# A change to a kernel

A Trainium2 kernel in raw Bass. Each change is traced through the code before it is run; then its result is given, and at the end why.

## The inputs

From the reference program:

~~~python
kernel_name = 'mk_gnn_preln_d4_gnn_r32_9dc3d6'
~~~

The reference program's inputs, by name, type and shape:

~~~text
x: float32 [3125, 128]
src: int32 [50000]
dst: int32 [50000]
edge_attr_256: float32 [50000, 256]
edge_weight: float32 [50000]
edge_weight1: float32 [50000, 1]
L0_gnn_W1: float32 [128, 128]
L0_gnn_Wt1: float32 [1, 128]
L0_gnn_a_src1: float32 [1, 8, 16]
L0_gnn_a_trg1: float32 [1, 8, 16]
L0_gnn_a_tp1: float32 [1, 8, 16]
L0_gnn_b1: float32 [128]
L0_gnn_Wskip1: float32 [128, 128]
L0_gnn_W2: float32 [128, 128]
L0_gnn_Wt2: float32 [1, 128]
L0_gnn_a_src2: float32 [1, 1, 128]
L0_gnn_a_trg2: float32 [1, 1, 128]
L0_gnn_a_tp2: float32 [1, 1, 128]
L0_gnn_b2: float32 [128]
L1_gnn_Ws: float32 [3, 128, 128]
L1_gnn_bs: float32 [3, 128]
L1_gnn_bn_gamma: float32 [512]
L1_gnn_bn_beta: float32 [512]
L1_gnn_Wout: float32 [512, 128]
L1_gnn_bout: float32 [128]
L2_gnn_W: float32 [256, 128]
L2_gnn_b: float32 [128]
L3_gnn_W_mix: float32 [128, 128]
L3_gnn_log_scale: float32 []
L3_gnn_filter_w: float32 []
L3_gnn_filter_b: float32 []
~~~

## The kernel

This version passes the check below. Parts that the changes do not touch are left out, as marked.

~~~python
import concourse.bass as bass
from concourse import mybir
from contextlib import ExitStack
dt = mybir.dt
F32, I32, BF16 = dt.float32, dt.int32, dt.bfloat16
ALU = mybir.AluOpType
ACT = mybir.ActivationFunctionType
AX = mybir.AxisListType
P = 128
N, E, F = 3125, 50000, 128
NT = -(-N // P)
NP = NT * P
LAST = N - (NT - 1) * P
G = 4
GS = G * P
U = 8
NG = -(-((E + NT * (P - 1)) // P) // (G * U)) * U
T = NG * G
TR = [(t, min(P, T - t)) for t in range(0, T, P)]
# ... lines 20 to 54 left out
    def sb(self, name, shape, d=F32):
        return self.ctx.enter_context(self.nc.sbuf_tensor(f"{self.name}_{name}", shape, d))
# ... lines 57 to 67 left out
        block = ph.block()
# ... lines 69 to 85 left out
HOLD = {"pairs": 8, "source": 6, "norm": 6}
# ... lines 87 to 89 left out
class AttrFetch:
    def __init__(self, nc, C, ph, a, kind, first):
        self.nc, self.C, self.kind, self.first = nc, C, kind, first
# ... lines 93 to 96 left out
    def gather(self, pool, k):
        n = self.first + k
        side, slot, turn = "DS"[n // NG], k % HOLD[self.kind], k // HOLD[self.kind]
# ... lines 100 to 125 left out
class Sorter:
    def __init__(self, nc, ph, C, side, ncol, rec, ntile, count, rec_dram):
        self.nc, self.C, self.ncol = nc, C, ncol
        self.rec, self.ntile, self.count, self.rec_dram = rec, ntile, count, rec_dram
        def sb(name, shape, d=F32):
            return ph.sb(name + side, shape, d)
# ... lines 132 to 148 left out
        self.p_w = [ph.ps(f"p_w{side}{q}", [P, 512]) for q in range(2)]
# ... lines 150 to 153 left out
        (self.chain, self.oh_made, self.ranked, self.taken, self.addr_ready, self.low_ready, self.counted,
         self.pad_stored, self.pads, self.rec_loaded, self.r_ready) = (ph.sem(x + side) for x in names.split())
        self.scattered = [ph.sem(f"scattered{side}{u}") for u in range(AHEAD)]
# ... lines 157 to 183 left out
    def rank(self, V, dve):
# ... lines 185 to 187 left out
        for b in range(NT):
# ... lines 189 to 191 left out
            nc.vector.tensor_tensor(self.tmp[:], self.cum[:, 0:n], self.p_w[b % 2][:, 0:n], ALU.add).then_inc(self.taken, 1)
# ... lines 193 to 209 left out
        V.stt(self.slot[:], self.slot[:], float(T), self.tmp[:], ALU.mult, ALU.add)
# ... lines 211 to 227 left out
    def prefixes(self, pe):
        nc, n = self.nc, self.ncol
        for b in range(NT):
# ... lines 231 to 233 left out
            nc.tensor.matmul(self.p_w[b % 2][:, 0:n], self.C.before16[:], self.ohb[:, b, :], start=True, stop=True)
            nc.tensor.matmul(self.p_t[b % 2][:, 0:n], self.C.ones16[:], self.ohb[:, b, :], start=True, stop=True).then_inc(self.ranked, 1)
    def count_nodes(self, pe):
        nc = self.nc
        for i in range(self.blocks):
            pe.wait_ge(self.low_ready, i + 1)
            for k in range(min(CB, self.ncol - i * CB)):
                c = i * CB + k
                last = nc.tensor.matmul(self.p_cnt[:], self.low[:, i % 2, k, :], self.ohb[:, :, c],
                                        start=(c == 0), stop=(c == self.ncol - 1))
            last.then_inc(self.counted, 1)
def sort_by_target(nc, C, a, rec, ntile, count, rec_dram):
    with Phase(nc, "sortD") as ph:
        j = Sorter(nc, ph, C, "D", CC, rec, ntile, count, rec_dram)
        keyi = ph.sb("keyi", [P, CC], I32)
        otheri = ph.sb("otheri", [P, CC], I32)
        w1f = ph.sb("w1f", [P, CC])
# ... lines 251 to 257 stand in the diff
        @block.sync
        def _(sp):
            sp.wait_ge(filled, 1)
            for to, frm in ((keyi, a["dst"]), (otheri, a["src"]), (w1f, a["edge_weight1"]), (wf, a["edge_weight"])):
                sp.dma_start(to[:, 0:EC], frm[0:EC * P].rearrange("(p c) -> p c", p=P)).then_inc(loaded, 16)
                sp.dma_start(to[0:ER, EC:EC + 1], frm[EC * P:E].unsqueeze(1)).then_inc(loaded, 16)
            j.pads_out(sp)
            sp.wait_ge(blanked, 1)
# ... lines 266 to 270 left out
            for k, (t, n) in enumerate(TR):
                sp.dma_start(C.loc["D"][t:t + n, :], loct[0:n, k, :]).then_inc(loc_stored, 16)
            sp.wait_ge(loc_stored, 16 * len(TR))
        @block.gpsimd
        def _(pool):
            nc.gpsimd.iota(C.tile_iota[:], [[1, T]], base=0, channel_multiplier=0,
# ... lines 277 to 288 left out
        def _(dve):
# ... lines 290 to 307 left out
            for k, (t, n) in enumerate(TR):
                last = nc.vector.tensor_copy(loct[0:n, k, :], p_tr[0:n, k, :])
            last.then_inc(tr_done, 1)
        @block.tensor
        def _(pe):
            j.prefixes(pe)
            j.count_nodes(pe)
            pe.wait_ge(j.rec_loaded, 16)
            for k, (t, n) in enumerate(TR):
                last = nc.tensor.transpose(p_tr[0:n, k, :], j.rec[:, t:t + n, 1], C.ident[:])
            last.then_inc(tr_ready, 1)
def sort_by_source(nc, C, rec, ntile, count, rec_dram):
    with Phase(nc, "sortS") as ph:
        j = Sorter(nc, ph, C, "S", T, rec, ntile, count, rec_dram)
        recd = C.rec["D"]
        block = ph.block()
        @block.sync
        def _(sp):
            j.pads_out(sp)
            j.records_in(sp)
            sp.wait_ge(j.rec_loaded, 16)
        @block.gpsimd
        def _(pool):
            j.scatter(pool, 1)
        @block.vector
        def _(dve):
# ... lines 334 to 343 left out
            V.link(nc.vector.tensor_copy(j.tmp[:], C.nt["D"][:]))
# ... lines 345 to 353 left out
        def _(pe):
            j.prefixes(pe)
            j.count_nodes(pe)
def list_items(nc, C, rec, key_src, key_dst, key_keep, places):
    with Phase(nc, "items") as top:
        loc_t = top.sb("loc_t", [P, 4, P], BF16)
        dl_t = top.sb("dl_t", [P, 4, P], BF16)
        dt_t = top.sb("dt_t", [P, 4, P], BF16)
# ... lines 362 to 368 stand in the diff
            loc = ph.sb("loc", [P, T])
            ntf = ph.sb("ntf", [P, T])
            real = ph.sb("real", [P, T])
            di = ph.sb("di", [P, 2, T], I32)
            p_tr = [ph.ps(f"p_tr{q}", [P, 4, P]) for q in range(4)]
            chain, prepared, turned, taken, loc_stored = (
                ph.sem(x) for x in ("chain", "prepared", "turned", "taken", "loc_stored"))
            block = ph.block()
            @block.sync
            def _(sp):
                sp.wait_ge(taken, 1)
                for k, (t, m) in enumerate(TR):
                    sp.dma_start(C.loc["S"][t:t + m, :], loct[0:m, k, :]).then_inc(loc_stored, 16)
                sp.wait_ge(loc_stored, 16 * len(TR))
            @block.vector
            def _(dve):
                V = Vector(nc, dve, chain)
                V.link(nc.vector.tensor_copy(C.index["S"], rec[:, :, 4].bitcast(I32)))
# ... lines 387 to 393 left out
                V.ts(loc[:], rec[:, :, 1], 1.0, ALU.add)
                V.link(nc.vector.tensor_copy(ntf[:], C.nt["S"][:]))
# ... lines 396 to 400 left out
                for k, (t, m) in enumerate(TR):
                    V.ts(loct[0:m, k, :], p_tr[0][0:m, k, :], -1.0, ALU.add)
# ... lines 403 to 410 left out
            def _(pe):
                pe.wait_ge(prepared, 1)
                for q, s in enumerate((loc, dlf, dtf, ntf)):
                    for k, (t, m) in enumerate(TR):
                        last = nc.tensor.transpose(p_tr[q][0:m, k, :], s[:, t:t + m], C.ident[:])
                last.then_inc(turned, 1)
        with Phase(nc, "itemsb") as ph:
# ... lines 418 to 538 left out
            def _(pe):
# ... lines 540 to 542 left out
                def pick_out(q, stands):
                    for half in range(2):
                        for m, s in enumerate(stands):
                            for k in range(4):
                                last = nc.tensor.matmul(p_q[q][:, half, :], s[:, k, :],
# ... lines 548 to 559 left out
def count_pairs(nc, C, a, key_src, key_dst, key_keep, places):
    OH, KB = 4, 8
    with Phase(nc, "pairs") as ph:
# ... lines 563 to 569 left out
        block = ph.block()
# ... lines 571 to 613 left out
        def _(dve):
            nc.vector.memset(blk[:, KB - 1], 0.0).then_inc(opened, 1)
            for g in range(NG_ITEMS):
                if g >= OH:
                    dve.wait_ge(summed[LANES // 2 - 1], g - OH + 1)
                for s, keys in enumerate((key_src, key_dst, key_keep)):
                    for q in range(LANES):
                        k = q * NG_ITEMS + g
                        last = nc.vector.tensor_scalar(oh[:, g % OH, s, q, :], C.iota16[:], keys[:, k:k + 1], None, ALU.is_equal)
                last.then_inc(matched, 1)
        @block.tensor
        def _(pe):
            pe.wait_ge(opened, 1)
            for g in range(NG_ITEMS):
                pe.wait_ge(matched, g + 1)
                for q in range(LANES):
# ... lines 630 to 635 left out
                    last = nc.tensor.matmul(at[:, P:2 * P], dst, src, start=False, stop=True)
                    if q % 2:
                        last.then_inc(summed[q // 2], 1)
# ... lines 639 to 649 left out
def behind(i, u, d):
    return (i + (u + d) // U if (u + d) // U else i), (u + d) % U
def nth(i, u, per=1):
    return i * (U * per) + (u + 1) * per
def tiles(i, u):
    return bass.ds(i * (U * G) + u * G, G)
def gather_groups(nc, pool, ring, indexed, table, rows, gathered, used):
    def issue(i, u):
        wait_apart(pool, indexed, nth(i, u))
# ... lines 659 to 663 left out
    with pool.Fori(1, NG // U) as i:
        for u in range(U):
            wait_apart(pool, used, nth(i - 1, u))
            issue(i, u)
def index_ring(nc, act, rows, ring, indexed):
    def index(i, u):
        nc.scalar.copy(ring[:, u, :], rows[:, tiles(i, u)]).then_inc(indexed, 1)
    return index
def load_key_rows(sp, loc, rowb, loaded, used):
    def issue(i, u):
        keys = loc[tiles(i, u), :].rearrange("t p -> (t p)").partition_broadcast(P)
        sp.dma_start(rowb[:, u, :], keys).then_inc(loaded[u], 16)
    for u in range(U):
        issue(0, u)
    with sp.Fori(1, NG // U) as i:
        for u in range(U):
            sp.wait_ge(used, nth(i - 1, u))
            issue(i, u)
NODE_TILE_LOADS = [0]
def node_tiles(eng, C, side, i, u):
    NODE_TILE_LOADS[0] += 1
    regs = [eng.alloc_register(f"node_tile{NODE_TILE_LOADS[0]}_{s}") for s in range(G)]
    eng.load(regs, C.nt[side][0:1, tiles(i, u)])
    return [eng.snap(r, donate=True, min_val=0, max_val=NT - 1) for r in regs]
# ... lines 688 to 690 left out
def turns(eng, step):
    for u in range(U):
        step(0, u, before=u)
    with eng.Fori(1, NG // U - 1) as i:
        for u in range(U):
            step(i, u)
    for u in range(U):
        step(NG // U - 1, u, left=U - 1 - u)
def tile_sums(nc, at, oh, rows):
    for k in range(G):
        last = nc.tensor.matmul(at(k), oh[:, k, :], rows[:, k, :], start=True, stop=True)
    return last
def sum_pass(nc, C, name, side, table, acc, squares=False, weights=None):
    W = 2 * F if squares else F
    with Phase(nc, name) as ph:
# ... lines 706 to 709 left out
        indexed, oh_ready, raw_ready, acc_done, acc_set, squared = (
            ph.sem(x) for x in ("indexed", "oh_ready", "raw_ready", "acc_done", "acc_set", "squared"))
        gathered = [ph.sem(f"gathered{u}") for u in range(U)]
        block = ph.block()
        @block.gpsimd
        def _(pool):
            gather_groups(nc, pool, ring, indexed, table, lambda u, k: g[:, u, k, 0:F], gathered, acc_done)
        @block.scalar
        def _(act):
            index = index_ring(nc, act, C.rec[side][:, :, 0].bitcast(I32), ring, indexed)
            def step(i, u, before=U, left=U):
                act.wait_ge(gathered[u], i * (16 * G) + 16 * G)
                if squares:
                    nc.scalar.activation(g[:, u, :, F:W], g[:, u, :, 0:F], ACT.Square).then_inc(squared, 1)
            for u in range(U):
                index(0, u)
            with act.Fori(0, NG // U - 1) as i:
                for u in range(U):
                    step(i, u)
                    index(i + 1, u)
            if squares:
                for u in range(U):
                    step(NG // U - 1, u)
        @block.vector
        def _(dve):
            nc.vector.memset(acc[:], 0.0).then_inc(acc_set, 1)
            def build(i, u):
                if weights is None:
                    one_hot(nc, C, side, oh[:, u], i, u).then_inc(oh_ready, 1)
                    return
                one_hot(nc, C, side, oh[:, u], i, u).then_inc(raw_ready, 1)
                dve.wait_ge(raw_ready, nth(i, u))
                w = weights[:, tiles(i, u)].unsqueeze(2).to_broadcast([P, G, P])
                nc.vector.tensor_tensor(oh[:, u], oh[:, u], w, ALU.mult).then_inc(oh_ready, 1)
            def step(i, u, before=U, left=U):
                if left:
                    build(*behind(i, u, 1))
                nt = node_tiles(dve, C, side, i, u)
                dve.wait_ge(acc_done, nth(i, u))
                for s in range(G):
                    dve.wait_ge(acc_set, nth(i, u, G) - G + 1 + s)
                    here = acc[:, bass.ds(nt[s], 1), :].squeeze(1)
                    nc.vector.tensor_tensor(here, here, ps[u][:, s, 0:W], ALU.add).then_inc(acc_set, 1)
            build(0, 0)
            turns(dve, step)
        @block.tensor
        def _(pe):
            with pe.Fori(0, NG // U) as i:
                for u in range(U):
                    pe.wait_ge(oh_ready, nth(i, u))
                    pe.wait_ge(gathered[u], i * (16 * G) + 16 * G)
                    if squares:
                        pe.wait_ge(squared, nth(i, u))
                    tile_sums(nc, lambda k: ps[u][:, k, 0:W], oh[:, u], g[:, u]).then_inc(acc_done, 1)
def gat_pass(nc, C, name, table, H, strg3, stp, acc, negm):
    W, D = F + H, F // H
    with Phase(nc, name) as ph:
        g = ph.sb("g", [P, U, G, W])
# ... lines 768 to 774 stand in the diff
        rrun = ph.sb("rrun", [P, 1])
        m1 = ph.sb("m1", [1, 1])
        nm = ph.sb("nm", [P, U])
        f = ph.sb("f", [P, U])
        ps = [ph.ps(f"ps{u % 2}", [P, G, 256]) for u in range(2)] * (U // 2)
        p_st = ph.ps("p_st", [P, 512])
        p_t = ph.ps("p_t", [P, P])
        p_m = ph.ps("p_m", [P, 1])
        names = ("indexed oht_ready oh_ready chain strg_done max_ready turned m1_ready spread negm_ready ex_ready "
                 "f_ready msg_ready acc_done acc_set")
        (indexed, oht_ready, oh_ready, chain, strg_done, max_ready, turned, m1_ready, spread, negm_ready, ex_ready,
         f_ready, msg_ready, acc_done, acc_set) = (ph.sem(x) for x in names.split())
        gathered = [ph.sem(f"gathered{u}") for u in range(U)]
        rows_loaded = [ph.sem(f"rows_loaded{u}") for u in range(U)]
        block = ph.block()
        @block.gpsimd
        def _(pool):
            gather_groups(nc, pool, ring, indexed, table, lambda u, k: g[:, u, k, :], gathered, msg_ready)
        @block.sync
        def _(sp):
            load_key_rows(sp, C.loc["D"], rowb, rows_loaded, oht_ready)
        @block.vector
        def _(dve):
# ... lines 798 to 800 left out
            nc.vector.memset(acc[:], 0.0).then_inc(acc_set, 1)
            dve.wait_ge(acc_set, 1)
            def turn_keys(i, u):
                dve.wait_ge(rows_loaded[u], i * 16 + 16)
                nc.vector.tensor_scalar(oht[:, u], rowb[:, u], C.iota_col[:], None, ALU.is_equal).then_inc(oht_ready, 1)
            def score(i, u):
                link = Chain(dve, chain, nth(i, u, LINKS) - LINKS)
                dve.wait_ge(gathered[u], i * (16 * G) + 16 * G)
                dve.wait_ge(strg_done, nth(i, u))
# ... lines 810 to 816 left out
            def greatest(i, u):
                dve.wait_ge(turned, nth(i, u))
                nc.vector.tensor_reduce(m1[:], p_t[0:1, :], AX.X, ALU.max).then_inc(m1_ready, 1)
            def take_greatest(i, u):
                dve.wait_ge(spread, nth(i, u))
                nc.vector.tensor_scalar(nm[:, u:u + 1], p_m[:], -1.0, None, ALU.mult).then_inc(negm_ready, 1)
            def add(i, u, nt, s):
                if s == 0:
                    dve.wait_ge(acc_done, nth(i, u))
                    dve.wait_ge(f_ready, nth(i, u))
                dve.wait_ge(acc_set, nth(i, u, G) - G + 1 + s)
                here = acc[:, bass.ds(nt[s], 1), :].squeeze(1)
# ... lines 829 to 832 left out
                put.then_inc(acc_set, 1)
            def match_keys(i, u):
                one_hot(nc, C, "D", oh[:, u], i, u).then_inc(oh_ready, 1)
            def step(i, u, before=U, left=U):
                dve.wait_ge(ex_ready, nth(i, u))
# ... lines 838 to 841 left out
                if before >= 1:
                    last_group = behind(i, u, -1)
                    nt = node_tiles(dve, C, "D", *last_group)
# ... lines 845 to 855 left out
                if before >= 1:
                    add(*last_group, nt, 3)
                if left >= 1:
                    take_greatest(*behind(i, u, 1))
                if left >= 2:
                    score(*behind(i, u, 2))
# ... lines 862 to 869 left out
            turns(dve, step)
            nt = node_tiles(dve, C, "D", NG // U - 1, U - 1)
            for s in range(G):
                add(NG // U - 1, U - 1, nt, s)
        @block.scalar
        def _(act):
            index = index_ring(nc, act, C.rec["D"][:, :, 0].bitcast(I32), ring, indexed)
            def step(i, u):
                act.wait_ge(negm_ready, nth(i, u))
                nc.scalar.activation(msg[:, u, :, F:W], z[:, u], ACT.Exp, bias=nm[:, u:u + 1]).then_inc(ex_ready, 1)
                nc.scalar.activation(f[:, u:u + 1], nm[:, (u - 1) % U:(u - 1) % U + 1], ACT.Exp, bias=nm[:, u:u + 1],
                                     scale=-1.0).then_inc(f_ready, 1)
                nc.scalar.copy(negm[:, bass.ds(i * U + u, 1)], nm[:, u:u + 1])
            for u in range(U):
                index(0, u)
            with act.Fori(0, NG // U - 1) as i:
                for u in range(U):
                    step(i, u)
                    index(i + 1, u)
            for u in range(U):
                step(NG // U - 1, u)
        @block.tensor
        def _(pe):
            def ahead(i, u):
                nt = node_tiles(pe, C, "D", i, u)
                pe.wait_ge(oht_ready, nth(i, u))
                for k in range(G):
                    last = nc.tensor.matmul(p_st[:, k * 3 * H:(k + 1) * 3 * H], oht[:, u, k * P:(k + 1) * P],
                                            strg3[:, bass.ds(nt[k], 1), :].squeeze(1), start=True, stop=True)
                last.then_inc(strg_done, 1)
            def turn_max(i, u):
                pe.wait_ge(max_ready, nth(i, u))
                nc.tensor.transpose(p_t[0:1, :], rrun[:], C.ident[:]).then_inc(turned, 1)
            def spread_max(i, u):
                pe.wait_ge(m1_ready, nth(i, u))
                nc.tensor.matmul(p_m[:], C.ones[0:1, :], m1[:], start=True, stop=True).then_inc(spread, 1)
            def step(i, u, before=U, left=U):
                if left >= 2:
                    ahead(*behind(i, u, 2))
                if left >= 1:
                    spread_max(*behind(i, u, 1))
                pe.wait_ge(oh_ready, nth(i, u))
                pe.wait_ge(msg_ready, nth(i, u))
                tile_sums(nc, lambda k: ps[u][:, k, 0:W], oh[:, u], msg[:, u]).then_inc(acc_done, 1)
                if left >= 2:
                    turn_max(*behind(i, u, 2))
# ... lines 916 to 918 left out
            ahead(0, 1)
            turn_max(0, 1)
            turns(pe, step)
def attention_pass(nc, C, name, side, ht, acc, run, cont):
    W = F + 1
    SCALE = float(F) ** -0.5
    with Phase(nc, name) as ph:
# ... lines 926 to 936 stand in the diff
        df = ph.sb("df", [P, U, G])
        f = ph.sb("f", [P, U, G])
        ps = [ph.ps(f"ps{u % 2}", [P, G, 256]) for u in range(2)] * (U // 2)
        p_g = [ph.ps(f"p_g{u}", [P, GS]) for u in range(2)]
        p_l = ph.ps("p_l", [P, GS])
        p_w = ph.ps("p_w", [P, G, P])
        names = ("opened chain turned gt_ready hts_ready pen_ready products m_ready f_ready e_ready "
                 "weights_turned wt_ready acc_done acc_set")
        (opened, chain, turned, gt_ready, hts_ready, pen_ready, products, m_ready, f_ready, e_ready,
         weights_turned, wt_ready, acc_done, acc_set) = (ph.sem(x) for x in names.split())
# ... lines 947 to 952 stand in the diff
            def load(i, u):
                loc = keys[tiles(i, u), :].rearrange("t p -> (t p)").partition_broadcast(P)
                sp.dma_start(rowb[:, u, :], loc).then_inc(rows_loaded[u], 16)
                rows = C.attr[side].rearrange("(n p g) f -> n p g f", p=P, g=G)[bass.ds(i * U + u, 1)].squeeze(0)
                sp.dma_start(g[:, u, :, 0:F], rows).then_inc(gathered[u], 16)
            for u in range(U):
                load(0, u)
            with sp.Fori(1, NG // U) as i:
                for u in range(U):
                    sp.wait_ge(pen_ready, nth(i - 1, u))
                    sp.wait_ge(acc_done, nth(i - 1, u))
                    load(i, u)
        @block.vector
        def _(dve):
# ... lines 967 to 971 left out
            link(nc.vector.tensor_tensor(cont[:, 1:T], C.nt[side][:, 1:T], C.nt[side][:, 0:T - 1], ALU.not_equal))
            link(nc.vector.tensor_scalar(cont[:], cont[:], -2.0 * BIG, None, ALU.mult))
            nc.vector.memset(acc[:], 0.0).then_inc(acc_set, 1)
            dve.wait_ge(acc_set, 1)
            def penalty(i, u):
                dve.wait_ge(rows_loaded[u], i * 16 + 16)
                nc.vector.tensor_scalar(pen[:, u % 2], rowb[:, u], C.iota_col[:], -4.0 * BIG, ALU.not_equal,
                                        ALU.mult).then_inc(pen_ready, 1)
            def add(i, u, nt, s):
                if s == 0:
                    dve.wait_ge(acc_done, nth(i, u))
                    dve.wait_ge(f_ready, nth(i, u))
                dve.wait_ge(acc_set, nth(i, u, G) - G + 1 + s)
# ... lines 985 to 993 stand in the diff
                wait_apart(dve, products, nth(i, u))
                for k in range(G):
                    tile = slice(k * P, (k + 1) * P)
                    most = nc.vector.tensor_tensor_reduce(out=low[:, u % 2, tile], in0=p_l[:, tile], in1=pen[:, u % 2, tile],
                                                          scale=1.0, scalar=-BIG, op0=ALU.add, op1=ALU.max,
                                                          accum_out=mt[:, k:k + 1])
                most.then_inc(chain, 1)
# ... lines 1001 to 1003 left out
                nc.vector.tensor_tensor_scan(run[:, bass.ds(t0 + 1, G)], cont[:, bass.ds(t0, G)], mt[:],
                                             run[:, bass.ds(t0, 1)], ALU.add, ALU.max).then_inc(chain, 1)
                dve.wait_ge(chain, done + 2)
                nc.vector.tensor_tensor(old[:], run[:, bass.ds(t0, G)], cont[:, bass.ds(t0, G)], ALU.add).then_inc(chain, 1)
                nc.vector.tensor_scalar(nmn[:, u], run[:, bass.ds(t0 + 1, G)], -SCALE, None, ALU.mult)
                dve.wait_ge(chain, done + 3)
                nc.vector.tensor_tensor(df[:, u], old[:], run[:, bass.ds(t0 + 1, G)], ALU.subtract).then_inc(m_ready, 1)
            def step(i, u, before=U, left=U):
                adding = before >= 3
                if adding:
                    back = behind(i, u, -3)
                    nt = node_tiles(dve, C, side, *back)
                    add(*back, nt, 0)
                if left >= 1:
                    penalty(*behind(i, u, 1))
                if adding:
                    add(*back, nt, 1)
# ... lines 1021 to 1033 stand in the diff
        @block.scalar
        def _(act):
# ... lines 1036 to 1049 stand in the diff
                    tile = slice(k * P, (k + 1) * P)
# ... lines 1051 to 1063 stand in the diff
                pe.wait_ge(gathered[u], i * 16 + 16)
                for k in range(G):
                    last = nc.tensor.transpose(p_g[u % 2][:, k * P:(k + 1) * P], g[:, u, k, 0:F], C.ident[:])
                last.then_inc(turned, 1)
            def turn_weights(i, u):
                pe.wait_ge(e_ready, nth(i, u))
                for k in range(G):
                    last = nc.tensor.transpose(p_w[:, k, :], e[:, u % 2, k * P:(k + 1) * P], C.ident[:])
                last.then_inc(weights_turned, 1)
            def multiply(i, u):
                pe.wait_ge(hts_ready, nth(i, u))
                pe.wait_ge(gt_ready, nth(i, u))
                for k in range(G):
# ... lines 1077 to 1083 stand in the diff
                if before >= 1:
                    pe.wait_ge(m_ready, nth(*behind(i, u, -1)))
                multiply(i, u)
# ... lines 1087 to 1093 stand in the diff
            turn_rows(0, 0)
            turns(pe, step)
            sums(NG // U - 1, U - 2)
            turn_weights(NG // U - 1, U - 1)
            sums(NG // U - 1, U - 1)
def turn_nodes(nc, C, name, h, ht):
    with Phase(nc, name) as ph:
        p_h = [ph.ps(f"p_h{q}", [P, 512]) for q in range(2)]
        turned, taken = ph.sem("turned"), ph.sem("taken")
        block = ph.block()
        @block.tensor
        def _(pe):
            for t in range(NT):
                if t % 4 == 0 and t >= 8:
                    pe.wait_ge(taken, t // 4 - 1)
                nc.tensor.transpose(p_h[t // 4 % 2][:, t % 4 * P:(t % 4 + 1) * P], h[:, t, :], C.ident[:]).then_inc(turned, 1)
        @block.scalar
        def _(act):
            for t in range(0, NT, 4):
                n = min(4, NT - t)
                act.wait_ge(turned, t + n)
                nc.scalar.copy(ht[:, t:t + n, :], p_h[t // 4 % 2][:, 0:n * P].rearrange("p (t n) -> p t n", n=P)).then_inc(taken, 1)
def linear(nc, C, name, parts, M, finish, store=None, beside=None):
    with Phase(nc, name) as ph:
        K = len(parts)
# ... lines 1119 to 1125 left out
        block = ph.block()
        if store is not None:
            @block.sync
            def _(sp):
                rows, table = store
                with sp.Fori(0, BATCHES) as i:
                    sp.wait_ge(finished, i + 1)
                    sp.dma_start(table.rearrange("(t p) w -> p t w", p=P)[:, bass.ds(i * NB, NB), :],
                                 rows[:, bass.ds(i * NB, NB), :]).then_inc(stored, 16)
                sp.wait_ge(stored, 16 * BATCHES)
        if beside is not None:
            @block.sync
            def _(sp):
                beside(sp)
        @block.vector
        def _(dve):
            def stage(i):
                for q, (x, _) in enumerate(parts):
                    nc.vector.tensor_copy(xs[:, q], x[:, bass.ds(i * NB, NB), :]).then_inc(staged, 1)
            stage(0)
            with dve.Fori(0, BATCHES - 1) as i:
# ... lines 1147 to 1153 left out
        def _(act):
            def take(i):
                for q in range(K):
                    act.wait_ge(turned, i * K + q + 1)
                    nc.scalar.copy(xt[:, q], p_t[q % 2][:, 0:NB, :]).then_inc(xt_ready, 1)
            take(0)
            with act.Fori(1, BATCHES) as i:
                wait_apart(act, multiplied, i)
                take(i)
        @block.tensor
        def _(pe):
            def turn(i):
                for q in range(K):
# ... lines 1167 to 1169 left out
                    for k in range(NB):
                        last = nc.tensor.transpose(p_t[q % 2][:, k, :], xs[:, q, k, :], C.ident[:])
                    last.then_inc(turned, 1)
            def multiply():
                for k in range(NB):
                    for q, (_, w) in enumerate(parts):
                        last = nc.tensor.matmul(p_y[:, k, 0:M], xt[:, q, k, :], w, start=(q == 0), stop=(q == K - 1))
                last.then_inc(multiplied, 1)
# ... lines 1178 to 1241 left out
        block = ph.block()
        @block.sync
        def _(sp):
            sp.dma_start(table.rearrange("(t p) w -> p t w", p=P), rows).then_inc(stored, 16)
            sp.wait_ge(stored, 16)
def gat_layer(nc, C, name, a, W, Wt, asrc, atrg, atp, b, Wskip, H, x, h, table, last_x=None):
    D, WD = F // H, F + H
    with Phase(nc, name) as top:
# ... lines 1250 to 1257 left out
        M = 2 * F if Wskip is not None else F
        w = top.sb("w", [P, M])
        ch = top.sb("ch", [P, H])
        pen = top.sb("pen", [P, T])
# ... lines 1262 to 1266 left out
            def _(sp):
                sp.dma_start(w[:, 0:F], W).then_inc(loaded, 16)
                if Wskip is not None:
                    sp.dma_start(w[:, F:M], Wskip).then_inc(loaded, 16)
                for k, v in enumerate((Wt, asrc, atrg, atp, b)):
                    sp.dma_start(rows[:, k, :], v.partition_broadcast(P)).then_inc(loaded, 16)
            @block.vector
            def _(dve):
                V = Vector(nc, dve, chain)
                dve.wait_ge(loaded, 16 * (6 + (Wskip is not None)))
                V.tt(tmp[:], rows[:, 0, :], rows[:, 3, :], ALU.mult)
                V.sum(ch[:], tmp[:].rearrange("p (h d) -> p h d", h=H))
                V.ts(pen[:], C.rec["D"][:, :, 1], 0.0, ALU.is_lt, -BIG, ALU.mult)
                V.tt(stp[:], C.rec["D"][:, :, 2].unsqueeze(2).to_broadcast([P, T, H]),
                     ch[:].unsqueeze(1).to_broadcast([P, T, H]), ALU.mult)
                V.tt(stp[:], stp[:], pen[:].unsqueeze(2).to_broadcast([P, T, H]), ALU.add)
# ... lines 1283 to 1292 left out
            def _(dve):
                V = Vector(nc, dve, chain)
                for k, to in ((1, tab[:, :, F:WD]), (2, strg[:])):
                    V.tt(tmp[:], tab[:, :, 0:F], per_feature(rows[:, k, :]), ALU.mult)
                    V.sum(to, tmp[:].rearrange("p t (h d) -> p t h d", h=H))
                V.bf16_terms([strg3[:, :, q * H:(q + 1) * H] for q in range(3)], strg[:])
        save_table(nc, C, name + "s", tab[:], table)
        gat_pass(nc, C, name + "p", table, H, strg3, stp, acc, negm)
        with Phase(nc, name + "c") as ph:
# ... lines 1302 to 1309 left out
            def _(act):
                act.wait_ge(asked, 1)
                nc.scalar.activation(fac[:], fac[:], ACT.Exp, bias=negm[:, NG - 1:NG], scale=-1.0).then_inc(given, 1)
                act.wait_ge(asked, 2)
                nc.scalar.activation(low[:], low[:], ACT.Exp).then_inc(given, 1)
# ... lines 1315 to 1344 left out
        block = ph.block()
        @block.scalar
        def _(act):
            roots(nc, act, stat[:, 1], stat[:, 0], to_root, rooted)
        @block.vector
        def _(dve):
            normalized_relu(Vector(nc, dve, chain), dve, x, h, tmp, stat, to_root, rooted)
LOADS = 3
SUMS = 6
# ... lines 1354 to 1359 left out
EXTRAS = 8
# ... lines 1361 to 1368 left out
def target_pass(nc, C, name, hd, hterms, tau, tterms, dinv, bias, strip, extra, strip_in, next_in, extra_in):
    with Phase(nc, name) as ph:
# ... lines 1371 to 1377 left out
        block = ph.block()
        by_target, by_source = target_strips(C), source_strips(C)
        @block.sync
        def _(sp):
            for j in range(LOADS, NT):
                sp.wait_ge(summed, j - LOADS + 1)
                if j == LOADS:
                    load_extras(sp, C, extra, 1, extra_in[1])
                sp.dma_start(strip[:, j % LOADS], by_target[j]).then_inc(strip_in[j % LOADS], 16)
            for i in range(LOADS):
                sp.wait_ge(summed, NT + i - LOADS + 1)
                sp.dma_start(strip[:, (NT + i) % LOADS], by_source[i]).then_inc(next_in[i % LOADS], 16)
        @block.tensor
        def _(pe):
            pe.wait_ge(extra_in[0], 32)
            with pe.Fori(0, NE // EXTRAS) as i:
# ... lines 1394 to 1396 left out
                for b in range(2):
                    pe.wait_ge(extra_taken, i * 2 + b + 1)
                    for k in range(4):
                        for q in range(3):
                            last = nc.tensor.matmul(px[b][:, k, :], extra[:, bass.ds(i * EXTRAS + b * 4 + k, 1), :].squeeze(1),
                                                    hterms[:, bass.ds(at[b * 4 + k], 1), q, :].squeeze(1),
                                                    start=(q == 0), stop=(q == 2))
                    last.then_inc(extra_summed, 1)
            for j in range(NT):
# ... lines 1406 to 1408 left out
                for i in range(NT):
                    last = nc.tensor.matmul(ps[j % SUMS][:, 0:3 * F], strip[:, j % LOADS, i, :],
                                            hterms[:, i].rearrange("p q f -> p (q f)"), start=(i == 0), stop=(i == NT - 1))
                last.then_inc(summed, 1)
# ... lines 1413 to 1443 left out
def source_pass(nc, C, name, a, first_attr, gg, tau, tterms, ocnt, old, new, strip, extra, strip_in, extra_in, real):
    GROUPS = 3
    with Phase(nc, name) as ph:
# ... lines 1447 to 1452 left out
        block = ph.block()
# ... lines 1454 to 1459 left out
        def _(pool):
            for k in range(FETCH["source"]):
                attr.gather(pool, k)
# ... lines 1463 to 1475 left out
        def _(pe):
            pe.wait_ge(extra_in[1], 32)
            with pe.Fori(0, NE // 4) as i:
# ... lines 1479 to 1481 left out
                for b in range(2):
                    pe.wait_ge(extra_taken, i * 2 + b + 1)
                    for k in range(2):
                        for h in range(2):
                            for q in range(3):
                                last = nc.tensor.matmul(px[b][:, k, h, :], extra[:, bass.ds(i * 4 + b * 2 + k, 1), :].squeeze(1),
                                                        tterms[:, bass.ds(at[b * 2 + k], 1), 3 * h + q, :].squeeze(1),
                                                        start=(q == 0), stop=(q == 2))
                    last.then_inc(extra_summed, 1)
            for i in range(NT):
# ... lines 1492 to 1494 left out
                for j in range(NT):
                    for h in range(2):
                        last = nc.tensor.matmul(ps[i % GROUPS][:, h, 0:3 * F], held(i)[:, j, :], terms(j, h),
                                                start=(j == 0), stop=(j == NT - 1))
                last.then_inc(summed, 1)
        @block.scalar
        def _(act):
            for i in range(NT):
                act.wait_ge(asked, i + 1)
                nc.scalar.activation(gg[:, i, :], gg[:, i, :], ACT.Tanh).then_inc(given, 1)
        @block.vector
        def _(dve):
# ... lines 1507 to 1529 left out
            def step(i):
                V.tt(tau[:, i, :], tau[:, i, :], old[:, i, :], ALU.subtract)
                dve.wait_ge(given, i + 1)
                V.tt(tau[:, i, :], tau[:, i, :], gg[:, i, :], ALU.mult)
                V.tt(new[:, i, :], tau[:, i, :], old[:, i, :], ALU.add)
# ... lines 1535 to 1548 left out
def gcn_layers(nc, C, name, a, x, h):
    L = 3
    with Phase(nc, name) as top:
# ... lines 1552 to 1566 left out
            def _(act):
                roots(nc, act, deg[:, 0], dinv[:], to_root, rooted)
            @block.sync
            def _(sp):
                sp.dma_start(ws[:], a["L1_gnn_Ws"].rearrange("l k m -> k l m")).then_inc(loaded, 16)
                sp.dma_start(wout[:], a["L1_gnn_Wout"].rearrange("(l k) m -> k l m", k=P)).then_inc(loaded, 16)
                sp.dma_start(bs[:, 0:L, :], a["L1_gnn_bs"].partition_broadcast(P)).then_inc(loaded, 16)
                sp.dma_start(bs[:, L, :], a["L1_gnn_bout"].partition_broadcast(P)).then_inc(loaded, 16)
                for k, v in enumerate(("bn_gamma", "bn_beta")):
                    sp.dma_start(gb[:, k], a["L1_gnn_" + v].rearrange("(l f) -> l f", f=F).partition_broadcast(P)).then_inc(loaded, 16)
                sp.wait_ge(loaded, 96)
            @block.vector
            def _(dve):
                V = Vector(nc, dve, chain)
                nc.vector.tensor_scalar(deg[:, 0], C.cnt["D"][:], 1.0, None, ALU.add).then_inc(to_root, 1)
                dve.wait_ge(rooted, 1)
                V.inverse_root(deg[:, 0], dinv[:], deg[:, 1])
                V.ts(ocnt[:], C.cnt["S"][:], 1.0, ALU.max)
                V.link(nc.vector.reciprocal(ocnt[:], ocnt[:]))
                V.ts(real[:], C.iota_col[:], float(LAST), ALU.is_lt)
# ... lines 1587 to 1623 left out
        with Phase(nc, name + "n") as ph:
# ... lines 1625 to 1632 left out
            def _(pool):
                for k in range(FETCH["norm"]):
                    attr.gather(pool, k)
            @block.sync
            def _(sp):
                for k in range(FETCH["norm"]):
                    attr.store(sp, k)
                attr.all_stored(sp)
            @block.scalar
            def _(act):
                roots(nc, act, var[:, 0], stat[:], to_root, rooted, L + 1)
# ... lines 1644 to 1668 left out
            def _(pe):
                def column_sums(k, y):
                    for t in range(NT):
                        last = nc.tensor.matmul(p_sum[k][:, 0:F], C.ones[:], y[:, t, :], start=(t == 0), stop=(t == NT - 1))
                    last.then_inc(given, 1)
# ... lines 1674 to 1688 left out
def attention_layer(nc, C, name, a, x, h):
    with Phase(nc, name) as top:
# ... lines 1691 to 1694 left out
        ht = top.sb("ht", [P, NT, F])
# ... lines 1696 to 1698 left out
        for side in "DS":
# ... lines 1700 to 1709 left out
            def _(act):
                act.wait_ge(asked, 1)
                nc.scalar.activation(m[:], m[:], ACT.Exp, scale=float(F) ** -0.5).then_inc(given, 1)
            @block.sync
            def _(sp):
                sp.dma_start(w[:], a["L2_gnn_W"].rearrange("(l k) m -> k l m", k=P)).then_inc(loaded, 16)
                sp.dma_start(b[:], a["L2_gnn_b"].partition_broadcast(P)).then_inc(loaded, 16)
                sp.wait_ge(loaded, 32)
# ... lines 1718 to 1746 left out
def filter_layer(nc, C, name, a, x, h, table):
    with Phase(nc, name) as top:
        agg = top.sb("agg", [P, NT, F])
        wt = top.sb("wt", [P, T])
        w = top.sb("w", [P, F])
        save_table(nc, C, name + "s", h[:], table)
        with Phase(nc, name + "a") as ph:
# ... lines 1754 to 1760 left out
            def _(sp):
                for k, n in enumerate(("log_scale", "filter_w", "filter_b")):
                    sp.dma_start(sc[:, k:k + 1], a["L3_gnn_" + n].partition_broadcast(P)).then_inc(loaded, 16)
                sp.dma_start(w[:], a["L3_gnn_W_mix"]).then_inc(loaded, 16)
                sp.wait_ge(loaded, 64)
            @block.scalar
            def _(act):
                act.wait_ge(loaded, 64)
                nc.scalar.activation(sc[:, 3:4], sc[:, 0:1], ACT.Exp).then_inc(given, 1)
                act.wait_ge(asked, 1)
                nc.scalar.activation(v[:, 0], v[:, 0], ACT.Exp, scale=-1.0).then_inc(given, 1)
                act.wait_ge(asked, 2)
                nc.scalar.activation(v[:, 1], v[:, 1], ACT.Exp, scale=-1.0).then_inc(given, 1)
            @block.vector
            def _(dve):
# ... lines 1776 to 1791 left out
                V.link(nc.vector.memset(wt[:], 0.0))
                V.link(nc.vector.copy_predicated(wt[:], oki[:], v[:, 0]))
        sum_pass(nc, C, name + "d", "D", table, agg, weights=wt)
# ... lines 1795 to 1799 left out
            def _(dve):
                V = Vector(nc, dve, chain)
                V.ts(deg[:], C.cnt["D"][:], 1.0, ALU.max)
                V.link(nc.vector.reciprocal(deg[:], deg[:]))
                V.tt(agg[:], agg[:], per_node(deg[:]), ALU.mult)
                V.tt(x[:], x[:], h[:], ALU.add)
        def finish(i, y):
            at = x[:, bass.ds(i * NB, NB), :]
# ... lines 1808 to 1811 left out
def program(nc, a, out):
    ctx = ExitStack()
    with ctx:
        def sb(name, shape, d=F32):
            return ctx.enter_context(nc.sbuf_tensor(name, shape, d))
        C = Shared()
        C.iota_row = sb("iota_row", [P, P])
        C.iota_col = sb("iota_col", [P, 1])
        C.ident = sb("ident", [P, P])
        C.ones = sb("ones", [P, P])
        C.before = sb("before", [P, P])
        C.iota16 = sb("iota16", [P, P], BF16)
        C.ones16 = sb("ones16", [P, P], BF16)
        C.before16 = sb("before16", [P, P], BF16)
        C.ext_col = sb("ext_col", [1, NE], I32)
        C.ext_row = sb("ext_row", [1, NE], I32)
        PASSED[:] = [nc.alloc_semaphore("passed")]
        constants(nc, C)
        C.rec, C.nt, C.cnt, C.loc, C.index = {}, {}, {}, {}, {}
        records = {}
# ... lines 1832 to 1838 stand in the diff
        C.index["D"], C.index["S"] = C.rec["D"][:, :, 4].bitcast(I32), index_s[:]
        C.attr = {side: nc.dram_tensor(f"attr{side}", [SLOTS, F], F32).ap() for side in "DS"}
        C.pairs = nc.dram_tensor("pairs", [STRIPS * STRIP, 2 * P], F16).ap()
        with Phase(nc, "graph") as top:
            C.tile_iota = top.sb("tile_iota", [P, T])
            C.pairs_cleared = top.sem("pairs_cleared")
            sort_by_target(nc, C, a, C.rec["D"], C.nt["D"], C.cnt["D"], records["D"])
            rec_s = top.sb("recS", [P, T, RW])
            sort_by_source(nc, C, rec_s, C.nt["S"], C.cnt["S"], records["S"])
# ... lines 1848 to 1854 left out
        t136 = nc.dram_tensor("table_heads", [NP, F + 8], F32).ap()
        t129 = nc.dram_tensor("table_head", [NP, F + 1], F32).ap()
        table = nc.dram_tensor("table", [NP, F], F32).ap()
# ... lines 1858 to 1861 left out
            def _(dve):
                nc.vector.memset(x[:, NT - 1, :], 0.0).then_inc(cleared, 1)
            @block.sync
            def _(sp):
                sp.wait_ge(cleared, 1)
                whole = (NT - 1) * P
                sp.dma_start(x[:, 0:NT - 1, :], a["x"][0:whole, :].rearrange("(t p) f -> p t f", p=P)).then_inc(loaded, 16)
                sp.dma_start(x[0:LAST, NT - 1, :], a["x"][whole:N, :]).then_inc(loaded, 16)
                sp.wait_ge(loaded, 32)
# ... lines 1871 to 1889 left out
            def _(sp):
                whole = (NT - 1) * P
                sp.dma_start(out[0:whole, :].rearrange("(t p) f -> p t f", p=P), x[:, 0:NT - 1, :]).then_inc(stored, 16)
                sp.dma_start(out[whole:N, :], x[0:LAST, NT - 1, :]).then_inc(stored, 16)
                sp.wait_ge(stored, 32)
# ... lines 1895 to 1913 left out
~~~

## The check

Each version is built for the chip and then run in the instruction-level simulator with its race detector on. The run must end, and the outputs must be finite and agree with the reference within bounds. A version can fail by a data race, a semaphore race, a deadlock, NaN or inf, wrong values, a read of memory that it has not written, or a refusal by the build. The simulator fills memory that was never written with NaN and refuses most reads of bytes that still belong to an earlier tile.

## Change 1, to the kernel above

~~~diff
--- before.py
+++ after.py
@@ -251,7 +251,7 @@
         wf = ph.sb("wf", [P, CC])
         blank = ph.sb("blank", [P, NT * 2 * P], F16)
         p_tr = ph.ps("p_tr", [P, 4, P])
-        loct = ph.sb("loct", [P, len(TR), P])
+        loct = ph.sb("loct", [P, len(TR), P], BF16)
         filled, loaded, blanked, tr_ready, tr_done, loc_stored = (
             ph.sem(x) for x in ("filled", "loaded", "blanked", "tr_ready", "tr_done", "loc_stored"))
         block = ph.block()
@@ -362,7 +362,7 @@
         nt_t = top.sb("nt_t", [P, 4, P], BF16)
         jj = top.sb("jj", [P, 3, 4])
         n = top.sb("n", [P, 4])
-        loct = top.sb("loct", [P, len(TR), P])
+        loct = top.sb("loct", [P, len(TR), P], BF16)
         with Phase(nc, "itemsa") as ph:
             dtf = ph.sb("dtf", [P, T])
             dlf = ph.sb("dlf", [P, T])
@@ -768,7 +768,7 @@
         msg = ph.sb("msg", [P, U, G, W])
         oh = ph.sb("oh", [P, U, G, P])
         oht = ph.sb("oht", [P, U, GS], BF16)
-        rowb = ph.sb("rowb", [P, U, GS])
+        rowb = ph.sb("rowb", [P, U, GS], BF16)
         ring = ph.sb("ring", [P, U, G], I32)
         z = ph.sb("z", [P, U, G, H])
         rm = ph.sb("rm", [P, 1])
@@ -926,11 +926,11 @@
         g = ph.sb("g", [P, U, G, W])
         gt = ph.sb("gt", [P, 2, GS])
         hts = ph.sb("hts", [P, 2, G, P])
-        pen = ph.sb("pen", [P, 2, GS])
+        pen = ph.sb("pen", [P, 2, GS], BF16)
         low = ph.sb("low", [P, 2, GS])
         e = ph.sb("e", [P, 2, GS])
         wt = ph.sb("wt", [P, 2, G, P])
-        rowb = ph.sb("rowb", [P, U, GS])
+        rowb = ph.sb("rowb", [P, U, GS], BF16)
         mt = ph.sb("mt", [P, G])
         old = ph.sb("old", [P, G])
         nmn = ph.sb("nmn", [P, U, G])
@@ -947,6 +947,16 @@
         gathered = [ph.sem(f"gathered{u}") for u in range(U)]
         rows_loaded = [ph.sem(f"rows_loaded{u}") for u in range(U)]
         block = ph.block()
+        @block.gpsimd
+        def _(pool):
+            def take_nodes(i, u, before=U, left=U):
+                nt = node_tiles(pool, C, side, i, u)
+                if before >= 2:
+                    pool.wait_ge(products, nth(*behind(i, u, -2)))
+                for k in range(G):
+                    last = nc.gpsimd.tensor_copy(hts[:, u % 2, k, :], ht[:, bass.ds(nt[k], 1), :].squeeze(1))
+                last.then_inc(hts_ready, 1)
+            turns(pool, take_nodes)
         @block.sync
         def _(sp):
             keys = C.loc[side]
@@ -985,9 +995,6 @@
                 here = acc[:, bass.ds(nt[s], 1), :].squeeze(1)
                 nc.vector.scalar_tensor_tensor(here, here, f[:, u, s:s + 1], ps[u][:, s, 0:W], ALU.mult,
                                                ALU.add).then_inc(acc_set, 1)
-            def take_weights(i, u):
-                dve.wait_ge(weights_turned, nth(i, u))
-                nc.vector.tensor_copy(wt[:, u % 2], p_w[:]).then_inc(wt_ready, 1)
             def greatest(i, u, add_last):
                 done = nth(i, u, LINKS) - LINKS + START
                 dve.wait_ge(pen_ready, nth(i, u))
@@ -1021,13 +1028,9 @@
                 greatest(i, u, lambda: add(*back, nt, 2) if adding else None)
                 if adding:
                     add(*back, nt, 3)
-                if before >= 1:
-                    take_weights(*behind(i, u, -1))
             penalty(0, 0)
             turns(dve, step)
             for u in (U - 3, U - 2, U - 1):
-                if u == U - 1:
-                    take_weights(NG // U - 1, U - 1)
                 nt = node_tiles(dve, C, side, NG // U - 1, u)
                 for s in range(G):
                     add(NG // U - 1, u, nt, s)
@@ -1036,14 +1039,13 @@
             def take_rows(i, u):
                 act.wait_ge(turned, nth(i, u))
                 nc.scalar.copy(gt[:, u % 2], p_g[u % 2][:]).then_inc(gt_ready, 1)
-            def take_nodes(i, u):
-                nt = node_tiles(act, C, side, i, u)
-                for k in range(G):
-                    last = nc.scalar.copy(hts[:, u % 2, k, :], ht[:, bass.ds(nt[k], 1), :].squeeze(1))
-                last.then_inc(hts_ready, 1)
+            def take_weights(i, u, before=U):
+                if before >= 2:
+                    act.wait_ge(acc_done, nth(*behind(i, u, -2)))
+                act.wait_ge(weights_turned, nth(i, u))
+                nc.scalar.copy(wt[:, u % 2], p_w[:]).then_inc(wt_ready, 1)
             def step(i, u, before=U, left=U):
                 if left >= 1:
-                    take_nodes(*behind(i, u, 1))
                     take_rows(*behind(i, u, 1))
                 act.wait_ge(m_ready, nth(i, u))
                 for k in range(G):
@@ -1051,13 +1053,11 @@
                     ex = nc.scalar.activation(e[:, u % 2, tile], low[:, u % 2, tile], ACT.Exp, bias=nmn[:, u, k:k + 1], scale=SCALE)
                 ex.then_inc(e_ready, 1)
                 nc.scalar.activation(f[:, u], df[:, u], ACT.Exp, scale=SCALE).then_inc(f_ready, 1)
-            take_nodes(0, 0)
+                if before >= 1:
+                    take_weights(*behind(i, u, -1), before=before - 1)
             take_rows(0, 0)
-            with act.Fori(0, NG // U - 1) as i:
-                for u in range(U):
-                    step(i, u)
-            for u in range(U):
-                step(NG // U - 1, u, left=U - 1 - u)
+            turns(act, step)
+            take_weights(NG // U - 1, U - 1)
         @block.tensor
         def _(pe):
             def turn_rows(i, u):
@@ -1077,7 +1077,9 @@
                     tile = slice(k * P, (k + 1) * P)
                     last = nc.tensor.matmul(p_l[:, tile], hts[:, u % 2, k, :], gt[:, u % 2, tile], start=True, stop=True)
                 last.then_inc(products, 1)
-            def sums(i, u):
+            def sums(i, u, before=U):
+                if before >= 2:
+                    pe.wait_ge(acc_set, nth(*behind(i, u, -2), G) + 1)
                 pe.wait_ge(wt_ready, nth(i, u))
                 tile_sums(nc, lambda k: ps[u][:, k, 0:W], wt[:, u % 2], g[:, u]).then_inc(acc_done, 1)
             def step(i, u, before=U, left=U):
@@ -1087,7 +1089,7 @@
                 if left >= 1:
                     turn_rows(*behind(i, u, 1))
                 if before >= 2:
-                    sums(*behind(i, u, -2))
+                    sums(*behind(i, u, -2), before=before - 2)
                 if before >= 1:
                     turn_weights(*behind(i, u, -1))
             pe.wait_ge(opened, 1)
@@ -1832,7 +1834,7 @@
         for s in "DS":
             C.nt[s] = sb(f"nt{s}", [P, T], I32)
             C.cnt[s] = sb(f"cnt{s}", [P, NT])
-            C.loc[s] = nc.dram_tensor(f"loc{s}", [T, P], F32).ap()
+            C.loc[s] = nc.dram_tensor(f"loc{s}", [T, P], BF16).ap()
             records[s] = nc.dram_tensor(f"records{s}", [SLOTS, RW], F32).ap()
         C.rec["D"] = sb("recD", [P, T, RW])
         index_s = sb("indexS", [P, T], I32)
~~~

### Trace

1. Hunks in order.
 - `sort_by_target`: `loct` becomes BF16.
 - `list_items`: `loct` becomes BF16.
 - `gat_pass`: `rowb` becomes BF16.
 - `attention_pass`: `pen` and `rowb` become BF16.
 - New gpsimd block: `take_nodes` writes `hts[:, u % 2]`, waits `products`, increments `hts_ready`.
 - DVE: `take_weights` is removed from the step and the tail.
 - Scalar: `take_nodes` leaves. `take_weights` enters, waits `acc_done` and `weights_turned`, and increments `wt_ready`. The loop becomes `turns(act, step)` plus a tail call.
 - PE: `sums` gains a wait on `acc_set`.
 - `program`: `C.loc[s]` in DRAM becomes BF16.

2. Does any DMA now cast? `sp.dma_start(C.loc["D"][t:t + n, :], loct[0:n, k, :])` and its S twin are BF16 on both ends. `load_key_rows` moves `C.loc["D"]` into BF16 `rowb`, and `load` in attention moves `keys = C.loc[side]` into BF16 `rowb`. The Trainium skill's DMA page allows casts only from GpSimd; none arises among the printed transfers. Readers of `C.loc` on omitted lines cannot be judged.

3. Are the values exact? `loct` holds record column 1, compared against `C.iota_col`, so real slots carry 0 to 127. The S side computes `p_tr[0] + (-1.0)` from loc+1, again small integers. BF16 holds integers up to 256 exactly. Pads are tested by `C.rec["D"][:, :, 1], 0.0, ALU.is_lt`, so they are negative and stay different from every iota value after rounding. `p_tr` stays fp32 in PSUM, and only the SBUF outputs narrow, so the PSUM write rule is untouched.

4. `pen` is either 0 or -4·BIG. Zero is exact, so real logits are unchanged. Rounding -4·BIG to 8 significant bits moves it under one percent, still far below the `-BIG` floor. BIG's definition is omitted; only a value near the fp32 limit would overflow. `tensor_tensor_reduce` writes fp32 `low` and fp32 `mt` with `in1=pen` in BF16. Each stream is converted to fp32 internally, and the accumulator output stays fp32.

5. New Pool block: operands `ht` and `hts` are in SBUF and fp32, with no PSUM. `node_tiles(pool, ...)` loads from `C.nt[side]`, written in the sorting phases. `ht` is filled by `turn_nodes`, a separate phase. Only the fourth copy increments. Could an earlier copy be unfinished on some Q7 core? Each core takes its share in order, and an instruction completes when all eight cores finish, so the fourth's completion covers the first three. No Pool copy reads what another wrote.

6. `hts` reuse. N=3125 and E=50000 give 53175//128 = 415, then ceil(415/32)=13, so NG=104 and NG//U=13.
 - First trips: (0,0) and (0,1) fill slots 0 and 1 without waiting. (0,2) waits products ≥ nth(0,0)=1, when `multiply(0,0)` has read slot 0.
 - Middle: (5,0) waits nth(4,6)=39, the multiply of group 38, and then overwrites slot 0 for group 40.
 - Last: (12,7) waits nth(12,5)=102.
 - PE waits `hts_ready` nth(i,u), one increment per group, 104 in all. That is closed in both directions.

7. `wt` and `p_w` on the scalar engine. Step (0,1) calls take_weights(0,0,before=0); step (0,3) calls take_weights(0,2,before=2), which waits acc_done ≥ 1, so `sums(0,0)` has read wt slot 0. In Fori at (5,0) the call is (4,7,before=7), waiting nth(4,5)=38: group 37 is summed before group 39 replaces slot 1. The tail (12,7) waits 102. For `p_w`, PE step n issues `sums(n-2)` before `turn_weights(n-1)`. `sums` waits wt_ready n-1, which is the completed copy out of `p_w` for group n-2. So PE cannot write that bank during the ACT read. In the tail, `sums(U-2)` likewise precedes `turn_weights(U-1)`.

8. The removed DVE copy used to sit after the adds. What orders `ps[u]`, two buffers, now? The sum of group n overwrites what `add(n-2)` reads. The new wait is `acc_set` ≥ nth(behind -2, G)+1. Group 2: step (0,4) calls sums(0,2,before=2), threshold nth(0,0,4)+1=5, being the memset plus four adds. Group 40: sums(5,0) waits nth(4,6,4)+1 = 128+28+1 = 157 = 1+4·39, all adds through group 38. Last group 103: nth(12,5,4)+1=409 = 1+4·102, so group 101's adds are done. DVE alone increments `acc_set`, and each add waits for the previous one, so the count is unambiguous. The bank collision warned of on the PSUM page is excluded.

9. What did the removed `weights_turned` wait on DVE protect besides that? `low[:, u % 2]` at group n overwrites what exp read at n-2. `greatest` waits `products` n+1. PE issues multiply(n) after turn_weights(n-2), which waited e_ready for n-2. The same chain shows `e[:, u % 2]` free before ACT writes group n: m_ready(n) follows products(n), and the transposes of n-2 finished first, because matmuls complete in program order. `nmn`, `df` and `f` are U deep: group n's DVE writes follow e_ready(n-2), and ACT had then passed group n-8.

10. `gt`: take_rows(n+1) waits turned(n+1), issued after multiply(n) on PE, so the gt slot of n-1 has been consumed. `p_g` of n+1 follows multiply(n-1), which waited gt_ready(n-1). Moving `take_nodes` off ACT removes nothing from either chain.

11. Deadlock, for generic group n.
 - PE step n needs m_ready(n-1), hts_ready(n), gt_ready(n), wt_ready(n-2), acc_set of n-4 and e_ready(n-1).
 - ACT step n-1 supplies gt(n), e(n-1) and wt(n-2). Its last wait is weights_turned(n-2), from PE step n-1.
 - DVE step n-1 supplies m(n-1) and the adds of n-4. These need acc_done(n-4), from PE step n-2.
 - ACT step n needs turned(n+1) and weights_turned(n-1), both in PE step n, whose turn_rows precedes sums. Its m_ready(n) needs DVE step n and products(n), also PE step n.
 - Pool n needs products(n-2).
 - Every dependence points back a step or earlier within one.
 
 Tail: sums(103) needs wt_ready 104 from the ACT tail call, which waits weights_turned 104, issued just before, and acc_done 102. DVE adds group 101 once acc_done is 102, which reaches 409, then 102 and 103.

12. Startup: `turns(act, step)` passes left=7-u at the end, as the old loop did, and before=0 skips take_weights at group 0. The calls produce 104 wt_ready increments: 103 in steps plus one tail. DVE tail adds need no weights wait, since `acc_done` implies the sum. `load` still waits pen_ready and acc_done before replacing `rowb` and `g`.

13. Weighing: no fault follows from the printed lines. Space only shrinks. The unseen bodies of `wait_apart`, BIG and other `C.loc` readers remain small risks. The riskiest new access is PE overwriting `ps[u]` now that DVE no longer gates `wt`; `pe.wait_ge(acc_set, nth(*behind(i, u, -2), G) + 1)` closes it. The forecast is that the check passes.

Verdict before the run: it passes the check (chance of passing: 84 in 100).

### Result

The version passed the check. It also gave the right result on a Trainium2 chip.

## Why change 1 passed

A near version failed with a data race:

~~~text
PsumBankConflict: PSUM bank conflict (core 0): PE WRITE(attD_ps0) and the earlier DVE READ(attD_ps0) both use PSUM bank 1, partitions 0-31, and nothing orders them: the earlier instruction is DVE instruction #9175 and engine PE is only synchronized with DVE instructions through #9174.
[cut]
~~~

From that version to this one:

~~~diff
--- before.py
+++ after.py
@@ -1078,5 +1078,7 @@
                     last = nc.tensor.matmul(p_l[:, tile], hts[:, u % 2, k, :], gt[:, u % 2, tile], start=True, stop=True)
                 last.then_inc(products, 1)
-            def sums(i, u):
+            def sums(i, u, before=U):
+                if before >= 2:
+                    pe.wait_ge(acc_set, nth(*behind(i, u, -2), G) + 1)
                 pe.wait_ge(wt_ready, nth(i, u))
                 tile_sums(nc, lambda k: ps[u][:, k, 0:W], wt[:, u % 2], g[:, u]).then_inc(acc_done, 1)
@@ -1088,5 +1090,5 @@
                     turn_rows(*behind(i, u, 1))
                 if before >= 2:
-                    sums(*behind(i, u, -2))
+                    sums(*behind(i, u, -2), before=before - 2)
                 if before >= 1:
                     turn_weights(*behind(i, u, -1))
~~~

The weakest place is the two-buffer `ps`. `sums` of group n overwrites the buffer that the adds of group n-2 read. Before the change, DVE ran `take_weights` after `add(*back, nt, 3)`, so `wt_ready` for n implied that all four adds of n-2 had finished. ACT now raises `wt_ready`, and its waits on `acc_done` and `weights_turned` say nothing of DVE's adds.

What remains is PE's wait on `m_ready`. In PE step n it covers group n-1, and DVE raises it at the end of `greatest`, ahead of the fourth add of group n-4. In that step PE issues the sums of n-2 into the same buffer. The message fits this exactly: PE is synchronized through #9174 (likely the `df` subtract that raises `m_ready`), while #9175 (likely the `s` = 3 add, reading `attD_ps0`) is unordered with the PE write.

`pe.wait_ge(acc_set, nth(*behind(i, u, -2), G) + 1)` closes it. `acc_set` gains one from the memset and four per group, so the thresholds are 5 for group 2, 157 for group 40 and 409 for group 103. `before=before - 2` omits the wait for groups 0 and 1, which have no predecessor in their buffer. The bank-collision rule is on the Trainium skill's PSUM page, and the message applies it.

The trace in hindsight. The forecast was right. Step 8 decided it: it asked what orders `ps[u]` once the DVE copy is gone and named the `acc_set` wait. Its 5, 157 and 409 recount correctly, as do the 39 and 102 of step 6, the 38 and 102 of step 7, and the 104 `wt_ready` increments of step 12.

One reason in step 9 is wrong for `f`: ACT writes `f` and the DVE adds read it, so DVE writes following `e_ready` do not cover it. ACT's wait on `m_ready` of group n does, because DVE issues the adds of n-8 well before it; the conclusion stands.

Step 8 did not say that inside the PE steps `m_ready` still covers everything before the fourth add; the message suggests this. For the last group, 103, it covers none of the adds of group 101, which DVE issues in its tail after the last `m_ready`. Steps 2, 4 and 13 left doubts on omitted lines: other readers of `C.loc`, the value of BIG, and `wait_apart`. Step 3 relies on pads being negative, whose fill is not printed. The simulator pass settles these for the check, and the chip run gave the right result for its inputs.

To carry over. When a PSUM evacuation moves to another engine, check what else its semaphore implied through the old engine's program order, here the last accumulate that reads a double-buffered bank, and find an explicit wait covering that read.
